# A change to a kernel

A Trainium2 kernel in raw Bass. Each change is traced through the code before it is run; then its result is given, and at the end why.

## The inputs

From the reference program:

~~~python
kernel_name = 'mk_perceiver_d2_seqx_r4_f1c90a'
~~~

The reference program's inputs, by name, type and shape:

~~~text
x: float32 [8, 64, 512]
ctx_1024: float32 [8, 1601, 256]
mask_BxS2_bf1: bool [8, 1601]
L0_xattn_Wq: float32 [512, 512]
L0_xattn_bq: float32 [512]
L0_xattn_Wk: float32 [256, 512]
L0_xattn_bk: float32 [512]
L0_xattn_Wv: float32 [256, 512]
L0_xattn_bv: float32 [512]
L0_xattn_Wkv_dca: float32 [256, 1024]
L0_xattn_bkv_dca: float32 [1024]
L0_xattn_qn_w: float32 [32]
L0_xattn_qn_b: float32 [32]
L0_xattn_kn_w: float32 [32]
L0_xattn_kn_b: float32 [32]
L0_xattn_kn_dca_w: float32 [32]
L0_xattn_kn_dca_b: float32 [32]
L0_xattn_Wo: float32 [512, 512]
L0_xattn_bo: float32 [512]
L0_attn_W_Q: float32 [16, 128, 512]
L0_attn_W_K: float32 [16, 128, 512]
L0_attn_W_V: float32 [16, 128, 512]
L0_attn_W_O: float32 [16, 512, 128]
L0_ffn_gate_w: float32 [8, 512]
L0_ffn_w_up: float32 [1408, 512]
L0_ffn_w_gate: float32 [1408, 512]
L0_ffn_w_down: float32 [512, 1408]
L0_ffn_up_A: float32 [8, 16, 512]
L0_ffn_up_B: float32 [8, 1408, 16]
L0_ffn_gate_A: float32 [8, 16, 512]
L0_ffn_gate_B: float32 [8, 1408, 16]
L0_ffn_down_A: float32 [8, 16, 1408]
L0_ffn_down_B: float32 [8, 512, 16]
L1_xattn_Wq: float32 [512, 2048]
L1_xattn_Wk: float32 [256, 1024]
L1_xattn_Wv: float32 [256, 1024]
L1_xattn_Wo: float32 [2048, 512]
L1_attn_w_qkv: float32 [2560, 512]
L1_attn_w_o: float32 [512, 2048]
L1_ffn_w_up: float32 [1024, 512]
L1_ffn_w_down: float32 [512, 1024]
~~~

## The kernel

This version passes the check below. Parts that the changes do not touch are left out, as marked.

~~~python
from contextlib import ExitStack
import numpy as np
import concourse.bass as bass
import concourse.mybir as mybir
F32 = mybir.dt.float32
F32R = mybir.dt.float32r
BF16 = mybir.dt.bfloat16
U8 = mybir.dt.uint8
U32 = mybir.dt.uint32
ALU = mybir.AluOpType
ACT = mybir.ActivationFunctionType
AX = mybir.AxisListType
P = 128
B, S, D = 8, 64, 512
T = B * S // P
DC = D // P
KEYS, DKV = 1601, 256
CC = DKV // P
# ... lines 19 to 24 left out
class Stage:
    held = []
    def __init__(self, nc, name):
        self.nc, self.name, self.stack = nc, name, ExitStack()
    def __enter__(self):
        return self
    def __exit__(self, *exc):
        return self.stack.__exit__(*exc)
    def sb(self, name, shape, dt=F32):
        return self.stack.enter_context(self.nc.sbuf_tensor(f"{self.name}_{name}", shape, dt))
    def psum(self):
        return self.stack.enter_context(self.nc.psum_tensor(f"{self.name}_ps", [P, 8, BANK], F32))
    def sem(self, name):
        Stage.held.append(self.nc.alloc_semaphore(f"{self.name}_{name}"))
        return Stage.held[-1]
# ... lines 40 to 53 left out
        self.steps, self.part, self.place, self.counts = steps, None, {}, {}
    def begin(self, part):
        self.part = part
# ... lines 57 to 65 left out
def split(v, hi, lo, exact):
    return v.tensor_tensor(lo, exact, hi.bitcast(F32), ALU.subtract)
def matmul3(pe, out, lhs, rhs, start, stop, **kw):
    pe.matmul(out, lhs[0], rhs[0], start=start, stop=False, **kw)
    pe.matmul(out, lhs[0], rhs[1], start=False, stop=False, **kw)
    return pe.matmul(out, lhs[1], rhs[0], start=False, stop=stop, **kw)
class Link:
    def __init__(self, st, name):
        self.sem, self.n = st.sem(name), 0
# ... lines 75 to 83 left out
    def __init__(self, st, c, ps, banks=(0, 1), transposed=True, apart=False):
        self.c, self.ps, self.banks, self.transposed, self.apart = c, ps, banks, transposed, apart
# ... lines 86 to 134 left out
    def __init__(self, st, c, ps, banks, xT, apart=False):
        super().__init__(st, c, ps, banks, apart=apart)
# ... lines 137 to 182 left out
        loaded = st.sem("loaded")
        with nc.Block() as block:
            @block.sync
            def _(sp):
                sp.dma_start(c.X[:, :, :], x.rearrange("b s d -> (b s) d").rearrange("(t p) d -> p t d", p=P)
                             ).then_inc(loaded, 16)
                sp.dma_start(c.ident[:, :], c.tables["identity"]).then_inc(loaded, 16)
                sp.wait_ge(loaded, 32)
            @block.vector
            def _(v):
                v.memset(c.minus_half[:, :], -0.5)
# ... lines 194 to 198 left out
            def _(sp):
                sp.dma_start(out.rearrange("b s d -> (b s) d").rearrange("(t p) d -> p t d", p=P), c.X[:, :, :]
                             ).then_inc(stored, 16)
                sp.wait_ge(stored, 16)
class SmallSoftmax:
    def __init__(self, st, scale, mask, groups=T, keys=P):
# ... lines 205 to 249 left out
KT = FULL + 1
QK_EPS = 1e-6
SCALE0 = HD0 ** -0.5
TILES = 2 * KT
# ... lines 254 to 269 left out
        ps = st.psum()
# ... lines 271 to 277 left out
        wo, bo = c.xn, st.sb("bo", [P, D])
        wo_loaded = st.sem("wo_loaded")
# ... lines 280 to 322 left out
        projected = st.sem("projected")
# ... lines 324 to 342 left out
            def _(sp):
                def load(sem, dst, src):
                    sp.dma_start(dst, src).then_inc(sem, 16)
                load(loaded_wq, wq[:, :, :], d["L0_xattn_Wq"].rearrange("(c p) n -> p c n", p=P))
                load(loaded_bq, bq[:, :], row(d["L0_xattn_bq"]).partition_broadcast(P))
                load(loaded_w, wraw[0][:, :, :], d["L0_xattn_Wk"].rearrange("(c p) n -> p c n", p=P))
                load(loaded_w, wraw[1][:, :, :], d["L0_xattn_Wv"].rearrange("(c p) n -> p c n", p=P))
                load(loaded_w, braw[:, 0:D], row(d["L0_xattn_bk"]).partition_broadcast(P))
                load(loaded_w, braw[:, D:2 * D], row(d["L0_xattn_bv"]).partition_broadcast(P))
                for b in range(B):
                    load(loaded_side, yside[b * DCA:(b + 1) * DCA, :], d["ctx_1024"][b, MAIN0:KEYS, :])
                load(loaded_side, wside[:, :, :], d["L0_xattn_Wkv_dca"].rearrange("(c p) n -> p c n", p=P))
                load(loaded_side, bside[:, :], row(d["L0_xattn_bkv_dca"][0:D]).partition_broadcast(P))
                for j in range(4):
                    rows = slice(32 * j, 32 * j + 32)
                    for tile, w, bias in ((qn, d["L0_xattn_qn_w"], d["L0_xattn_qn_b"]), (kn, d["L0_xattn_kn_w"], d["L0_xattn_kn_b"]),
                                          (sn, d["L0_xattn_kn_dca_w"], d["L0_xattn_kn_dca_b"])):
                        for i, a in enumerate((w, bias)):
                            sp.dma_start(tile[rows, i:i + 1], a.rearrange("(p a) -> p a", a=1)).then_inc(loaded_m, 16)
                sp.dma_start(mask[:, :], c.tables["side_mask"]).then_inc(loaded_mask, 16)
                load_context(sp, d["ctx_1024"][0])
# ... lines 364 to 576 left out
def x0_main_attention(nc, c, d, ps, qT, wkv, bk, kn, ctxT, y, load_context, y_loaded, load_output):
    with Stage(nc, "x0b") as st:
# ... lines 579 to 584 left out
        yT = [st.sb(f"yT{i}", [P, CC, MAIN0 + 1], F32R) for i in range(2)]
# ... lines 586 to 639 left out
        k_done, sq_done, w_made, w_done, rstd_done = (st.sem("k_done"), st.sem("sq_done"), st.sem("w_made"),
                                                      st.sem("w_done"), st.sem("rstd_done"))
        w_kept, w_turned = st.sem("w_kept"), st.sem("w_turned")
        v_done, q_placed = st.sem("v_done"), st.sem("q_placed")
        begun, scored, kept, max_done = st.sem("begun"), st.sem("scored"), st.sem("kept"), st.sem("max_done")
# ... lines 645 to 661 left out
        with nc.Block() as block:
            @block.sync
            def _(sp):
                for b in range(1, B):
                    sp.wait_ge(y_done, 8 * b)
                    load_context(sp, d["ctx_1024"][b])
                load_output(sp)
# ... lines 669 to 847 left out
                steps(lambda e: deviations(0, e[1], e[2]) if e[0] == "T" else None, step)
            @block.vector
            def _(v):
# ... lines 851 to 867 left out
                def take(seq, e):
                    bank, nth = place[seq, e]
                    if e[0] == "Y":
# ... lines 871 to 873 left out
                        hi, lo = (a[:, ch, t0 * P:t0 * P + n] for a in yT)
# ... lines 875 to 1048 left out
def x0_output(nc, c, d, ps, ctxT, wo, bo, wo_loaded):
    with Stage(nc, "x0c") as st:
        projected, biased = st.sem("projected"), st.sem("biased")
        with nc.Block() as block:
            @block.tensor
            def _(pe):
                pe.wait_ge(wo_loaded, 32)
                for t in range(T):
                    for g in range(HG0):
                        mm = pe.matmul(ps[:, t, :], ctxT[:, g, t * P:(t + 1) * P], wo[:, g, :],
                                       start=(g == 0), stop=(g == HG0 - 1))
                    mm.then_inc(projected, 1)
            @block.vector
            def _(v):
                v.wait_ge(wo_loaded, 32)
                for t in range(T):
                    v.tensor_tensor(c.X[:, t, :], c.X[:, t, :], bo[:, :], ALU.add).then_inc(biased, 1)
                for t in range(T):
                    v.wait_ge(biased, t + 1)
                    v.wait_ge(projected, t + 1)
                    v.tensor_tensor(c.X[:, t, :], c.X[:, t, :], ps[:, t, :], ALU.add)
HA, HDA = 16, 128
def self_attention_0(nc, c, d):
    with Stage(nc, "a0") as st:
        ps = st.psum()
        wn = [[st.sb(f"wn{u}{k}", [P, D]) for k in range(3)] for u in range(2)]
        won = [st.sb(f"won{u}", [P, DC, P]) for u in range(2)]
        split_pair = lambda name, shape: [st.sb(f"{name}{i}", shape, F32R) for i in ("hi", "lo")]
# ... lines 1077 to 1080 left out
        zT = [split_pair(f"zT{u}", [P, 2, T // 2, P]) for u in range(2)]
# ... lines 1082 to 1094 left out
        z_hi, z_done = st.sem("z_hi"), st.sem("z_done")
        projected, apart = st.sem("projected"), st.sem("apart")
# ... lines 1097 to 1113 left out
        for part in ("prologue", "body", "last"):
# ... lines 1115 to 1138 left out
        with nc.Block() as block:
            @block.sync
            def _(sp):
                def load_qkv(u, h):
                    for k, w in enumerate(sources):
                        sp.dma_start(wn[u][k][:, :], w[h].rearrange("a e d -> (a e) d")).then_inc(wn_loaded[u], 16)
                def load_out(u, h):
                    sp.dma_start(won[u][:, :, :], d["L0_attn_W_O"][h].rearrange("a (t p) e -> p (a t) e", p=P)
                                 ).then_inc(won_loaded[u], 16)
                for u in range(2):
                    load_qkv(u, slice(u, u + 1))
                    load_out(u, slice(u, u + 1))
                    sp.dma_start(causal[S * u:S * u + S, :], c.tables["causal"][S * u:S * u + S, S * u:S * u + S]
                                 ).then_inc(mask_loaded, 16)
                with sp.Fori(0, HA // 2 - 1) as i:
                    for u in range(2):
                        sp.wait_ge(wT_done, 3 * (2 * i + u) + 3)
                        load_qkv(u, bass.ds(2 * i + u + 2, 1))
                        sp.wait_ge(wo_done, 2 * i + u + 1)
                        load_out(u, bass.ds(2 * i + u + 2, 1))
            @block.gpsimd
            def _(g):
                ln.gpsimd(g)
            @block.tensor
            def _(pe):
                pe.sem_inc(sm.probs_flipped, 2)
                pe.sem_inc(sm.masked, 2)
                def body(part, i, first):
                    for off, op, k in plan(part):
# ... lines 1168 to 1209 left out
                        if op == "F":
                            pe.wait_ge(sm.probs_ready, h + 1)
                            tiles = sm.probs[u][:, :, :].rearrange("p t k -> p (t k)")
# ... lines 1213 to 1242 left out
            def _(act):
                def body(part, i, first):
                    for off, op, k in plan(part):
# ... lines 1246 to 1254 left out
                        if op == "W":
                            hi = wvT[0][:, :, u, :] if k == 2 else wT[u][k][0][:, :, :]
# ... lines 1257 to 1278 left out
            def _(v):
# ... lines 1280 to 1284 left out
                def body(part, i, first):
                    for off, op, k in plan(part):
# ... lines 1287 to 1298 left out
                        if op in "WG":
                            src, done = wait_full(v, part, i, (off, op, k))
                            src = src.rearrange("p (j e) -> p j e", j=DC)
                            if op == "W":
                                v.wait_ge(wT_hi, 3 * h + (k + 1))
                                hi, lo = [a[:, :, u, :] for a in wvT] if k == 2 else [a[:, :, :] for a in wT[u][k]]
                            else:
                                v.wait_ge(wo_hi, h + 1)
                                hi, lo = [a[:, :].rearrange("p (j e) -> p j e", j=DC) for a in woT[u]]
# ... lines 1308 to 1324 left out
        ps = st.psum()
# ... lines 1326 to 1332 left out
def ffn_routing(nc, c, d, ps, cb, mk, a0, ad, bdT):
    with Stage(nc, "fr") as st:
# ... lines 1335 to 1345 left out
        pair = st.sb("pair", [P, 2, T, 2])
# ... lines 1347 to 1350 left out
        loaded, loaded_b = st.sem("loaded"), st.sem("loaded_b")
# ... lines 1352 to 1361 left out
            def _(sp):
                for dst, src in ((gw[:, :], d["L0_ffn_gate_w"]), (pick[:, :, :], c.tables["pick"]), (expert[:, :], c.tables["expert"]),
                                 (an[0][:, :], d["L0_ffn_up_A"].rearrange("e r d -> (e r) d")),
                                 (an[1][:, :], d["L0_ffn_gate_A"].rearrange("e r d -> (e r) d"))):
                    sp.dma_start(dst, src).then_inc(loaded, 16)
                for t in range(DC):
                    sp.dma_start(bdn[:, t, :].rearrange("p (e r) -> p e r", e=E),
                                 d["L0_ffn_down_B"][:, t * P:(t + 1) * P, :].rearrange("e p r -> p e r")
                                 ).then_inc(loaded_b, 16)
            @block.gpsimd
            def _(g):
                ln.gpsimd(g)
# ... lines 1374 to 1416 left out
            def _(act):
                act.wait_ge(gw_flipped, 1)
                act.activation(gwT[:, :, :], ps[:, 2, 0:DC * E].rearrange("p (j e) -> p j e", j=DC), ACT.Copy
                               ).then_inc(gw_done, 1)
                for k in range(2):
                    act.wait_ge(an_flipped, k + 1)
                    act.activation(aT[k][:, :, :].rearrange("p j e -> p (j e)"), ps[:, 3 + k, :], ACT.Copy
                                   ).then_inc(aT_done, 1)
                act.wait_ge(bd_flipped, 1)
                act.activation(bdT[:, :], ps[:, 5, :], ACT.Copy).then_inc(bd_flipped, 1)
                ln.scalar(act)
                act.wait_ge(exp_in, 1)
                act.activation(pairT[:, 0, :], pairT[:, 0, :], ACT.Exp).then_inc(exp_out, 1)
# ... lines 1430 to 1467 left out
def ffn_hidden(nc, c, d, ps, cb, mk, a0, ad, bdT):
    with Stage(nc, "fh") as st:
        split_pair = lambda name, shape: [st.sb(f"{name}{i}", shape, F32R) for i in ("hi", "lo")]
# ... lines 1471 to 1482 left out
        both = [st.sb(f"both{u}", [P, B * S]) for u in range(2)]
# ... lines 1484 to 1486 left out
        loaded = [st.sem(f"loaded{u}") for u in range(2)]
        loaded_d = [st.sem(f"loaded_d{u}") for u in range(2)]
        x_hi, x_done = st.sem("x_hi"), st.sem("x_done")
        w_hi, w_done = st.sem("w_hi"), st.sem("w_done")
# ... lines 1491 to 1496 left out
        projected = st.sem("projected")
# ... lines 1498 to 1502 left out
        U, G, LOW = ps[:, 2, :], ps[:, 3, :], (ps[:, 4, :], ps[:, 5, :])
# ... lines 1504 to 1516 left out
        for part in ("prologue", "body", "last"):
# ... lines 1518 to 1541 left out
        with nc.Block() as block:
# ... lines 1543 to 1570 left out
            def _(pe):
# ... lines 1572 to 1575 left out
                def body(part, i, first):
                    for off, op, k in plan(part):
# ... lines 1578 to 1592 left out
                        if op in "UG":
# ... lines 1594 to 1601 left out
                            if k == 0 and m == 0:
                                pe.wait_ge(w_done, 3 * h + 3)
# ... lines 1604 to 1613 left out
                for t in range(T):
# ... lines 1615 to 1621 left out
                    pe.matmul(bank, low[0][:, cols], bdT[:, :], start=False, stop=True).then_inc(projected, 1)
            @block.scalar
            def _(act):
# ... lines 1625 to 1631 left out
                def body(part, i, first):
                    for off, op, k in plan(part):
# ... lines 1634 to 1636 left out
                        if op == "w":
                            act.activation(wT[u][k][0][:, :], src, ACT.Copy).then_inc(w_hi, 1)
                        if op == "l":
                            act.activation(adT[u][:, :], src[:, 2 * P:3 * P], ACT.Copy).then_inc(w_hi, 1)
                            act.activation(bT[u][0][:, :], src[:, 0:2 * P], ACT.Copy).then_inc(w_hi, 1)
# ... lines 1642 to 1650 left out
            def _(g_):
                def body(part, i, first):
                    for off, op, k in plan(part):
                        u, h = (off + 1) % 2, first + off
                        if op == "G" and k == 1:
                            hi, lo = (a[:, bass.ds(h, 1), :].rearrange("p a n -> p (a n)") for a in mixed)
                            g_.wait_ge(both_done, h + 1)
                            g_.sem_inc(apart, 1)
                            g_.tensor_copy(hi, both[u][:, :]).then_inc(mixed_hi, 1)
                            g_.wait_ge(mixed_hi, h + 1)
                            g_.sem_inc(apart, 1)
                            split(g_, hi, lo, both[u][:, :]).then_inc(mixed_done, 1)
                steps(g_, body)
            @block.vector
            def _(v):
# ... lines 1666 to 1670 left out
                for n, (exact, (hi, lo)) in enumerate(parts):
                    v.wait_ge(x_hi, n + 1)
                    split(v, hi, lo, exact).then_inc(x_done, 1)
                v.wait_ge(x_done, DC + 4)
                def body(part, i, first):
                    for off, op, k in plan(part):
                        u, h = (off + 1) % 2, first + off
                        if op in "wld":
                            src, done = wait_full(v, part, i, (off, op.upper(), k))
                            if op == "d":
                                v.wait_ge(wd_hi, h + 1)
                                hi, lo = (a[:, bass.ds(h, 1), :].rearrange("p a n -> p (a n)") for a in wdT)
                            elif op == "w":
                                v.wait_ge(w_hi, 4 * h + (k + 1))
                                hi, lo = (a[:, :] for a in wT[u][k])
                            else:
                                v.wait_ge(w_hi, 4 * h + 4)
                                hi, lo = (a[:, :] for a in bT[u])
                            split(v, hi, lo, src[:, 0:2 * P] if op == "l" else src).then_inc(done, 1)
                            wait_copied(v, part, i, (off, op.upper(), k))
                            v.sem_inc(wd_done if op == "d" else w_done, 1)
                        if op == "G":
                            v.wait_ge(silu_done, 2 * h + k + 3)
                            v.wait_ge(g_ready, 2 * h + k + 1)
                            v.tensor_tensor(prod[k], silu[k], G, ALU.mult).then_inc(prod_done, 1)
                            v.wait_ge(prod_done, 2 * h + k + 3)
                            v.tensor_tensor(ch[u][k], prod[k], cb[k][:, :], ALU.mult).then_inc(ch_done, 1)
                            if k == 1:
# ... lines 1699 to 1702 left out
                                v.tensor_tensor(both[u][:, :], ch[u][0], ch[u][1], ALU.add
# ... lines 1704 to 1710 left out
                v.tensor_tensor(low[0][:, :], low[0][:, :], low[1][:, :], ALU.add).then_inc(low_done, 1)
                for t in range(T):
                    v.wait_ge(projected, t + 1)
                    v.tensor_tensor(c.X[:, t, :], c.X[:, t, :], ps[:, (2, 3, 6, 7)[t], :], ALU.add)
H1, HD1, KV1 = 16, 128, 8
PAIRS1 = H1 // 2
# ... lines 1717 to 1722 stand in the diff
        qz = st.sb("qz", [P, H1, B * S])
        wkT = st.sb("wkT", [P, KV1, CC * P])
        y = st.sb("y", [P, KT, DKV])
# ... lines 1726 to 1728 left out
        def load_context(sp, row, j):
            t0, n = QUADS1[j]
            if n > 1:
                sp.dma_start(y[:, t0:t0 + n, :], row[t0 * P:(t0 + n) * P].rearrange("(t p) n -> p t n", p=P)
                             ).then_inc(y_loaded[j], 16)
            else:
# ... lines 1735 to 1741 stand in the diff
        wq = st.sb("wq", [P, DC, H1 * HD1])
        w2 = [st.sb(f"wq{i}", [P, DC, H1 * HD1], F32R) for i in ("hi", "lo")]
        xT = [st.sb(f"xT{i}", [P, DC, B * S], F32R) for i in ("hi", "lo")]
        ln = NormSplit(st, c, ps, (0, 1, 6, 7), xT)
        wk = st.sb("wk", [P, CC, KV1 * HD1])
        w_hi, w_done, first_done = st.sem("w_hi"), st.sem("w_done"), st.sem("first_done")
        wq_loaded, wk_loaded = [st.sem(f"wq_loaded{i}") for i in range(PARTS)], st.sem("wk_loaded")
        mask_cleared = st.sem("mask_cleared")
        part = lambda i: slice(i * H1 * HD1 // PARTS, (i + 1) * H1 * HD1 // PARTS)
        flips = [Bank(st, ps, 2 + i, 0) for i in range(2)]
        q_banks = [Bank(st, ps, 4 + i, 0) for i in range(2)]
        with nc.Block() as block:
            @block.sync
            def _(sp):
                for i in range(PARTS):
                    sp.dma_start(wq[:, :, part(i)], d["L1_xattn_Wq"][:, part(i)].rearrange("(c p) n -> p c n", p=P)
                                 ).then_inc(wq_loaded[i], 16)
                    if i == 0:
                        sp.dma_start(wk[:, :, :], d["L1_xattn_Wk"].rearrange("(c p) n -> p c n", p=P)).then_inc(wk_loaded, 16)
                for j in range(len(QUADS1)):
                    load_context(sp, d["ctx_1024"][0], j)
                sp.wait_ge(mask_cleared, 1)
                for b in range(B):
                    keys = d["mask_BxS2_bf1"][b:b + 1, :]
                    sp.dma_start(mask8[KT * b:KT * b + FULL, :], keys[:, 0:FULL * P].rearrange("a (t p) -> (a t) p", p=P)
                                 ).then_inc(mask_loaded, 16)
                    sp.dma_start(mask8[KT * b + FULL:KT * b + KT, 0:TAIL1], keys[:, FULL * P:KEYS]).then_inc(mask_loaded, 16)
            @block.gpsimd
            def _(g):
                ln.gpsimd(g)
                g.wait_ge(w_hi, 1)
                split(g, w2[0][:, :, part(0)], w2[1][:, :, part(0)], wq[:, :, part(0)]).then_inc(first_done, 1)
                g.memset(mask8[:, :], 0).then_inc(mask_cleared, 1)
            @block.tensor
            def _(pe):
# ... lines 1777 to 1786 left out
                for h in range(H1):
# ... lines 1788 to 1790 left out
                    else:
                        pe.wait_ge(w_done, h // 2)
                    for j in range(DC):
                        mm = matmul3(pe, out, [a[:, j, h * P:(h + 1) * P] for a in w2], [a[:, j, :] for a in xT],
# ... lines 1795 to 1797 left out
            def _(act):
                for bank in (*flips, *q_banks):
                    act.sem_inc(bank.free, 1)
                def high(i):
                    act.wait_ge(wq_loaded[i], 16)
                    act.activation(w2[0][:, :, part(i)], wq[:, :, part(i)], ACT.Copy).then_inc(w_hi, 1)
                high(0)
                ln.scalar(act)
                high(1)
                for f in range(KV1 // 2):
                    src = flips[f % 2].wait_full(act, 0, f // 2)
                    act.activation(wkT[:, 2 * f:2 * f + 2, :].rearrange("p m n -> p (m n)"), src, ACT.Copy
                                   ).then_inc(flips[f % 2].free, 1)
                for h in range(H1):
                    if h % 2 == 0 and h < H1 - 4:
                        high(h // 2 + 2)
                    src = q_banks[h % 2].wait_full(act, 0, h // 2)
                    act.activation(qz[:, h, :], src, ACT.Copy).then_inc(q_banks[h % 2].free, 1)
            @block.vector
            def _(v):
                ln.vector(v)
                ln.vector_low(v)
                for i in range(1, PARTS):
                    v.wait_ge(w_hi, i + 1)
                    split(v, w2[0][:, :, part(i)], w2[1][:, :, part(i)], wq[:, :, part(i)]).then_inc(w_done, 1)
def x1_attention(nc, c, d, ps, qz, wkT, y, mask8, load_context, y_loaded, mask_loaded):
    with Stage(nc, "x1b") as st:
        LIFE, LAG_SUB, LAG_HI, LAG_LO, LAG_PV = 17, 14, 15, 16, 17
        SLOTS = LIFE + 1
        COLS = H1 * S // 2
        yv = [st.sb(f"yv{i}", [P, KT, DKV], F32R) for i in range(2)]
        yT = [st.sb(f"yT{i}", [P, CC, KEYS], F32R) for i in range(2)]
        qy = [st.sb(f"qy{i}", [P, CC, H1 * S], F32R) for i in range(2)]
        ring = st.sb("ring", [P, SLOTS, COLS])
        p2 = [st.sb(f"p{i}", [P, 4, COLS], F32R) for i in ("hi", "lo")]
        out_sb = st.sb("out_sb", [P, CC, COLS])
        py = st.sb("py", [P, CC, COLS])
        maskT = st.sb("maskT", [P, KT * B])
        keymask = st.sb("keymask", [P, KT])
        rowmax = st.sb("rowmax", [P, 2, 4])
        inverse = st.sb("inverse", [P, 2, 4])
        wv = c.xn[:, :, :].rearrange("p t n -> p (t n)").rearrange("p (k n) -> p k n", k=CC)
# ... lines 1840 to 1845 stand in the diff
        HERE = {1: ("Y", 2, 0), 3: ("Y", 2, 1), 5: ("Y", 3, 0), 6: ("Y", 3, 1), 7: ("Q", 1, 0), 8: ("Q", 1, 1)}
# ... lines 1847 to 1852 stand in the diff
            if n in AHEAD and part != "last":
                return 1, AHEAD[n], PIECES + list(AHEAD).index(n)
            return None
        def piece_parts(kind, i, ch):
            if kind == "Q":
                return [a[:, ch, COLS * i:COLS * (i + 1)] for a in qy]
            t0, n = QUADS1[i]
            return [a[:, ch, t0 * P:t0 * P + (n * P if n > 1 else TAIL1)] for a in yT]
# ... lines 1861 to 1865 left out
        piece_full, piece_hi, piece_done = st.sem("piece_full"), st.sem("piece_hi"), st.sem("piece_done")
        yv_hi, yv_done = st.sem("yv_hi"), st.sem("yv_done")
        scored, max_done, kept = st.sem("scored"), st.sem("max_done"), st.sem("kept")
        shifted, exp_done, summed = st.sem("shifted"), st.sem("exp_done"), st.sem("summed")
        p_hi, p_done, pv_done = st.sem("p_hi"), st.sem("p_done"), st.sem("pv_done")
        max_flipped, rowmax_done = st.sem("max_flipped"), st.sem("rowmax_done")
# ... lines 1872 to 1877 stand in the diff
            for n in range(TILES):
                step("first", 0, 0, n)
# ... lines 1880 to 1883 left out
            for n in range(TILES + 22):
                step("last", B - 1, (B - 1) % 2, n)
        with nc.Block() as block:
            @block.sync
            def _(sp):
                sp.dma_start(wv, d["L1_xattn_Wv"].rearrange("(c p) n -> p c n", p=P)).then_inc(wv_loaded, 16)
                with sp.Fori(0, B - 1) as b:
                    sp.wait_ge(piece_done, PIECES * b + (PIECES - 2))
# ... lines 1892 to 1897 stand in the diff
                    out = ps[:, YQ_BANK + ch, :]
                    if not (isinstance(number, int) and number < 2):
                        pe.wait_ge(piece_done, number - 1)
# ... lines 1901 to 1907 left out
                    else:
                        for h in range(4 * i, 4 * i + 4):
                            mm = pe.matmul(out[:, (h % 4) * P:(h % 4 + 1) * P], wkT[:, h, ch * P:(ch + 1) * P],
                                           qz[:, 2 * h:2 * h + 2, bass.ds(seq * S, S)], start=True, stop=True)
# ... lines 1912 to 1915 left out
                pe.transpose(ps[:, X_BANK, 0:KT * B], mask_rows[0:KT * B, :], c.ident[0:KT * B, 0:KT * B]
                             ).then_inc(mask_flipped, 1)
# ... lines 1918 to 1923 stand in the diff
                        pe.wait_ge(rowmax_done, 2 * seq + f + 1)
                        if not (part == "first" and f == 0):
# ... lines 1926 to 1931 left out
                    if f is not None:
                        pe.wait_ge(summed, (KT - 1) * (2 * seq + f + 1))
                        pe.wait_ge(rowmax_done, 2 * B if part == "last" and f == 1 else 2 * seq + f + 2)
# ... lines 1935 to 1944 left out
                    if n < TILES:
# ... lines 1946 to 1948 left out
                        if needed:
                            pe.wait_ge(piece_done, PIECES * seq + needed)
                        if not (part == "first" and n < 2):
                            pe.wait_ge(kept, TILES * seq + (n - 1))
                        for ch in range(CC):
                            mm = matmul3(pe, ps[0:m, S_BANK + n % 2, :], [a[:, ch, kt * P:kt * P + m] for a in yT],
                                         [a[:, ch, COLS * half:COLS * (half + 1)] for a in qy],
# ... lines 1956 to 1958 left out
                    if f is not None:
                        pe.wait_ge(max_done, (KT - 1) * (2 * seq + f + 1))
                        pe.wait_ge(out_done, 2 * seq + f + 1)
# ... lines 1962 to 1965 left out
                    if t is not None:
# ... lines 1967 to 1969 left out
                        if half == 0:
                            pe.wait_ge(yv_done, KT * (seq if t >= 0 else seq - 1) + (kt + 1))
# ... lines 1972 to 1977 left out
                        mm.then_inc(pv_done, 1)
                    made = piece_at(part, n)
# ... lines 1980 to 1985 stand in the diff
                        if part == "first":
                            pe.wait_ge(wv_loaded, 16)
                        for i in range(4):
                            pair = 4 * (f % 2) + i
                            for ch in range(CC):
                                mm = pe.matmul(ps[:, X_BANK, i * P:(i + 1) * P], wv[:, ch, pair * P:(pair + 1) * P],
# ... lines 1992 to 1997 stand in the diff
                    t = lagged(part, n, LAG_SUB)
                    if t is not None and t % KT:
# ... lines 2000 to 2002 left out
                        if kt == 1:
                            g_.wait_ge(sum_flipped, 2 * seq + t // KT + 1)
                            old = ring[0:m, key_slot(par, t - 1, LIFE), :]
                        else:
                            g_.wait_ge(summed, (KT - 1) * (2 * seq + t // KT) + (kt - 1))
                        g_.wait_ge(exp_done, TILES * seq + (t + 1))
                        g_.sem_inc(apart, 1)
                        g_.tensor_tensor(total[half][0:m, :], old, src, ALU.add).then_inc(summed, 1)
                    kt = n - SPLIT_FROM
                    if 0 <= kt < KT:
                        m = size(kt)
# ... lines 2014 to 2019 stand in the diff
                v.wait_ge(mask_loaded, 2 * B * 16)
                v.tensor_scalar(mask_rows[0:KT * B, :], mask8[:, :], 1.0, BIG, ALU.subtract, ALU.mult).then_inc(mask_ready, 1)
                v.wait_ge(mask_flipped, 1)
                v.tensor_copy(maskT[:, :], ps[:, X_BANK, 0:KT * B]).then_inc(ready, 1)
                def low_piece(kind, i, ch, number):
                    hi, lo = piece_parts(kind, i, ch)
                    v.wait_ge(piece_hi, number + 1)
                    split(v, hi, lo, ps[:, YQ_BANK + ch, 0:piece_width(kind, i)]).then_inc(piece_done, 1)
                for number, (kind, i, ch) in enumerate(AHEAD.values()):
                    low_piece(kind, i, ch, number)
                def step(part, seq, par, n):
                    t = lagged(part, n, LAG_LO)
                    if t is not None:
# ... lines 2033 to 2035 left out
                        split(v, p2[0][0:m, slot, :], p2[1][0:m, slot, :], ring[0:m, key_slot(par, t, LIFE), :]
                              ).then_inc(p_done, 1)
                    t = lagged(part, n, LAG_SUB)
                    if t is not None:
# ... lines 2040 to 2043 left out
                        v.wait_ge(kept, TILES * seq + (t + 1))
                        v.tensor_tensor(slot, slot, ps[0:m, M_BANK, :], ALU.subtract).then_inc(shifted, 1)
                    f = half_at(part, n, 28)
                    if f is not None:
                        inv = inverse[:, f % 2, :]
                        v.wait_ge(sum_flipped, 2 * seq + f + 3)
                        v.tensor_reduce(inv, four(ps[:, X_BANK, :]), AX.X, ALU.add).then_inc(rowsum_done, 1)
# ... lines 2051 to 2056 left out
                    if made:
                        low_piece(*made[1], PIECES * seq + made[2])
                    if n < TILES and n % KT:
# ... lines 2060 to 2062 left out
                        if kt == 1:
                            v.wait_ge(kept, TILES * seq + n)
# ... lines 2065 to 2070 left out
                        v.scalar_tensor_tensor(run[half][0:m, :], ps[0:m, S_BANK + n % 2, :], keymask[0:m, kt:kt + 1],
                                               old, ALU.add, ALU.max).then_inc(max_done, 1)
                    f = half_at(part, n, 13)
                    if f is not None:
                        v.wait_ge(max_flipped, 2 * seq + f + 1)
                        v.tensor_reduce(rowmax[:, f % 2, :], four(ps[:, X_BANK, :]), AX.X, ALU.max).then_inc(rowmax_done, 1)
                    f = half_at(part, n, 30)
                    if f is not None:
                        v.wait_ge(sum_spread, 2 * seq + f + 1)
                        v.wait_ge(out_full, 2 * seq + f + 1)
# ... lines 2081 to 2093 stand in the diff
                act.wait_ge(ready, 1)
                set_keymask(slice(0, KT))
                for number, (kind, i, ch) in enumerate(AHEAD.values()):
                    high_piece(kind, i, ch, number)
                def step(part, seq, par, n):
# ... lines 2099 to 2106 left out
                    if made:
                        high_piece(*made[1], PIECES * seq + made[2])
# ... lines 2109 to 2123 left out
                    if n < TILES:
# ... lines 2125 to 2136 left out
                        act.activation(ring[0:m, key_slot(par, n, LIFE), :], ps[0:m, S_BANK + n % 2, :], ACT.Identity,
                                       bias=keymask[0:m, kt:kt + 1]).then_inc(kept, 1)
                    if n == TILES - 1 and part != "last":
                        act.wait_ge(max_done, (KT - 1) * (2 * seq + 2))
                        act.wait_ge(kept, TILES * seq + TILES)
# ... lines 2142 to 2151 left out
                    f = half_at(part, n, 34)
                    if f is not None:
                        act.wait_ge(out_full, 2 * seq + f + 2)
# ... lines 2155 to 2209 stand in the diff
    with Stage(nc, "a1") as st:
        ps = st.psum()
        split_pair = lambda name, shape: [st.sb(f"{name}{i}", shape, F32R) for i in ("hi", "lo")]
# ... lines 2213 to 2215 left out
        wT = [split_pair(f"wT{u}", [P, DC * P]) for u in range(2)]
        woT = [split_pair(f"woT{u}", [P, D]) for u in range(2)]
        wkT = split_pair("wkT", [P, DC, 2, HDR])
        wvT = st.sb("wvT", [P, DC, HDR])
        xT = split_pair("xT", [P, DC, B * S])
        zT = [split_pair(f"zT{u}", [P, 2, T // 2, P]) for u in range(2)]
# ... lines 2222 to 2240 left out
        z_hi, z_done = st.sem("z_hi"), st.sem("z_done")
# ... lines 2242 to 2246 left out
        projected = st.sem("projected")
        full = [st.sem(f"full{i}") for i in range(4)]
        free = [st.sem(f"free{i}") for i in range(4)]
        def window(off, text):
            return [(off + {"W": 1, "Q": 1, "A": 1, "F": -1, "V": -1, "O": -2}.get(w[0], 0), w[0], int(w[1:] or 0))
                    for w in text.split()]
        HEAD = "W R0 F0 F1 O G S Q N V C"
        INNER = "W R0 F0 F1 O G S Q N V"
        TAIL = "W R0 A0 F0 F1 O G A1 S"
        PAIRS = KVR * PAIRSR
        STEPS = KVR - 1
        def plan(part):
            if part == "prologue":
                return (window(1, "A0 L A1 W X") + window(2, "B") + window(1, "Q") + window(2, "R1 W R0 G S C Q N")
                        + window(3, "W R0 F0 F1 G S Q N V"))
# ... lines 2262 to 2267 left out
        for part in ("prologue", "body", "last"):
# ... lines 2269 to 2296 left out
        with nc.Block() as block:
# ... lines 2298 to 2336 left out
            def _(g_):
                ln.gpsimd(g_)
                g_.wait_ge(tables_loaded, 80)
                def body(part, i, first):
                    for off, op, k in plan(part):
                        if op != "R":
                            continue
                        n = rotation_no(part, i, off, k)
                        src = plain[2 if k else off % 2]
                        g_.wait_ge(plain_done, n + 1)
                        first_query = k == 0 and (off + 2) % PAIRSR == 0
                        g_.wait_ge(rotated, n if first_query else n + 1)
                        g_.sem_inc(apart, 1)
                        g_.tensor_tensor(straight[k][:, :], src[:, :], cosine[:, :], ALU.mult).then_inc(straight_done, 1)
                steps(g_, body)
                gpsimd_after(g_)
            @block.tensor
            def _(pe):
                pe.sem_inc(sm.probs_flipped, 2)
                pe.sem_inc(sm.masked, 2)
                def body(part, i, first):
                    for off, op, k in plan(part):
# ... lines 2359 to 2432 left out
                        if op == "V":
                            used = [sched.find(part, i, name)[0] for name in fills(off, op, k)]
# ... lines 2435 to 2464 left out
            def _(act):
                def body(part, i, first):
                    for off, op, k in plan(part):
# ... lines 2468 to 2489 left out
                        if op == "A":
                            both = src[:, 0:DC * HDR].rearrange("p (j n) -> p j n", n=HDR)
# ... lines 2492 to 2510 left out
            def _(v):
# ... lines 2512 to 2515 left out
                def body(part, i, first):
                    for off, op, k in plan(part):
# ... lines 2518 to 2537 left out
                        if op == "A":
                            if k == 0:
                                src, done = wait_full(v, part, i, (off, op, k))
                                v.wait_ge(kv_hi, 2 * g + 2)
                                both = src[:, 0:DC * HDR].rearrange("p (j n) -> p j n", n=HDR)
# ... lines 2543 to 2570 left out
def self_attention_1_and_ffn(nc, c, d):
    with Stage(nc, "fw") as st:
# ... lines 2573 to 2577 left out
        loaded, hada_loaded = [st.sem(f"loaded{k}") for k in range(2)], st.sem("hada_loaded")
# ... lines 2579 to 2601 left out
def ternary_ffn(nc, c, d, wn, signed, wsum, loaded, signs_done, sums_done, low):
    with Stage(nc, "tf") as st:
        ps = st.psum()
# ... lines 2605 to 2610 left out
        xT = [st.sb(f"xT{i}", [P, DC, B * S], F32R) for i in ("hi", "lo")]
# ... lines 2612 to 2615 left out
        hT = [st.sb(f"hT{i}", [P, 8, P], F32R) for i in ("hi", "lo")]
# ... lines 2617 to 2628 left out
        both = lambda ap: ap.rearrange("p a n -> p (a n)")
# ... lines 2630 to 2635 left out
            def _(g):
                ln.gpsimd(g)
                for t in range(T):
                    rows = slice(t * P, (t + 1) * P)
                    g.wait_ge(x_hi, t + 1)
                    split(g, xT[0][:, :, rows], xT[1][:, :, rows], c.xT[:, :, rows]).then_inc(x_done, 1)
# ... lines 2642 to 2852 left out
        self.X = sb("X", [P, T, D])
# ... lines 2854 to 2888 left out
~~~

## The check

Each version is built for the chip and then run in the instruction-level simulator with its race detector on. The run must end, and the outputs must be finite and agree with the reference within bounds. A version can fail by a data race, a semaphore race, a deadlock, NaN or inf, wrong values, a read of memory that it has not written, or a refusal by the build. The simulator fills memory that was never written with NaN and refuses most reads of bytes that still belong to an earlier tile.

## Change 1, to the kernel above

~~~diff
--- before.py
+++ after.py
@@ -1717,6 +1717,8 @@
 SCALE1 = HD1 ** -0.5
 TAIL1 = KEYS - FULL * P
 QUADS1 = [(0, 4), (4, 4), (8, 4), (FULL, 1)]
+OUT_PAIR = 2
+OUT_BANKS = (0, 1, 5, 6)
 def cross_attention_1(nc, c, d):
     with Stage(nc, "x1") as st:
         ps = st.psum()
@@ -1735,7 +1737,6 @@
                 sp.dma_start(y[0:TAIL1, FULL, :], row[FULL * P:KEYS]).then_inc(y_loaded[j], 16)
         x1_queries(nc, c, d, ps, qz, wkT, mask8, load_context, mask_loaded)
         x1_attention(nc, c, d, ps, qz, wkT, y, mask8, load_context, y_loaded, mask_loaded)
-        x1_output(nc, c, d, ps, qz)
 def x1_queries(nc, c, d, ps, qz, wkT, mask8, load_context, mask_loaded):
     PARTS = H1 // 2
     with Stage(nc, "x1a") as st:
@@ -1840,6 +1841,11 @@
         run = [c.xT[:, f, :] for f in range(2)]
         total = [c.xT[:, 2 + f, :] for f in range(2)]
         mask_rows = ring[:, 0, 0:P]
+        pair = lambda ap: ap.rearrange("p (h n) -> p h n", h=OUT_PAIR)
+        tiles = OUT_PAIR * D // DKV
+        wo = [pair(y[:, tiles * i:tiles * (i + 1), :].rearrange("p t n -> p (t n)")) for i in range(3)]
+        w2 = [[pair(a[:, 0, 0:OUT_PAIR * D]) for a in both] for both in (qy, yT)]
+        z2 = [[pair(a[:, 1, 0:OUT_PAIR * B * S]) for a in both] for both in (qy, yT)]
         S_BANK, O_BANK, M_BANK, YQ_BANK, X_BANK = 0, 2, 4, 5, 7
         size = lambda kt: P if kt < FULL else TAIL1
         four = lambda ap: ap.rearrange("p (t n) -> p t n", t=4)
@@ -1847,6 +1853,7 @@
         AHEAD = {14: ("Q", 0, 0), 16: ("Q", 0, 1), 19: ("Y", 0, 0), 20: ("Y", 0, 1), 21: ("Y", 1, 0), 22: ("Y", 1, 1)}
         PIECES = len(HERE) + len(AHEAD)
         SPLIT_FROM = 5
+        W_AT, Z_AT, NEXT_AT = TILES + 1, TILES + 10, TILES + 17
         def piece_at(part, n):
             if n in HERE:
                 return 0, HERE[n], len(AHEAD) + list(HERE).index(n)
@@ -1872,6 +1879,9 @@
         max_spread = st.sem("max_spread")
         sum_flipped, rowsum_done = st.sem("sum_flipped"), st.sem("rowsum_done")
         sum_spread, out_kept = st.sem("sum_spread"), st.sem("out_kept")
+        wo_loaded = [st.sem(f"wo_loaded{i}") for i in range(H1 // OUT_PAIR)]
+        w_hi, w_done, z_hi, z_done = st.sem("w_hi"), st.sem("w_done"), st.sem("z_hi"), st.sem("z_done")
+        used, projected = st.sem("used"), st.sem("projected")
         normed, out_full, out_done = st.sem("normed"), st.sem("out_full"), st.sem("out_done")
         apart = st.sem("apart")
         def steps(eng, step):
@@ -1892,6 +1902,13 @@
                     for j in range(len(QUADS1)):
                         sp.wait_ge(yv_done, KT * b + (min(4 * j + 4, KT)))
                         load_context(sp, d["ctx_1024"][bass.ds(b + 1, 1)].rearrange("a k n -> (a k) n"), j)
+                sp.wait_ge(piece_done, PIECES * B)
+                sp.wait_ge(yv_done, KT * B)
+                for i in range(H1 // OUT_PAIR):
+                    if i >= len(wo):
+                        sp.wait_ge(w_done, i - len(wo) + 1)
+                    sp.dma_start(wo[i % len(wo)], d["L1_xattn_Wo"][i * OUT_PAIR * P:(i + 1) * OUT_PAIR * P, :]
+                                 .rearrange("(h p) n -> p h n", p=P)).then_inc(wo_loaded[i], 16)
             @block.tensor
             def _(pe):
                 def make_piece(seq, kind, i, ch, number):
@@ -1918,6 +1935,21 @@
                 pe.wait_ge(ready, 1)
                 for number, (kind, i, ch) in enumerate(AHEAD.values()):
                     make_piece(0, kind, i, ch, number)
+                def make_output(i):
+                    pe.wait_ge(w_done, i + 1)
+                    pe.wait_ge(z_done, i + 1)
+                    if i == 0:
+                        pe.wait_ge(kept, TILES * B)
+                    last = i == H1 // OUT_PAIR - 1
+                    for t in range(T):
+                        for j in range(OUT_PAIR):
+                            mm = matmul3(pe, ps[:, OUT_BANKS[t], :], [a[:, j, t * P:(t + 1) * P] for a in z2[i % 2]],
+                                         [a[:, j, :] for a in w2[i % 2]], start=(i == 0 and j == 0),
+                                         stop=(last and j == OUT_PAIR - 1))
+                        if last:
+                            mm.then_inc(projected, 1)
+                    if not last:
+                        mm.then_inc(used, 1)
                 def step(part, seq, par, n):
                     f = half_at(part, n, 14)
                     if f is not None:
@@ -1980,6 +2012,8 @@
                     if made:
                         ahead, (kind, i, ch), number = made
                         make_piece(seq + ahead, kind, i, ch, PIECES * seq + number)
+                    if part == "last" and n == TILES + 19:
+                        make_output(0)
                     f = half_at(part, n, 33)
                     if f is not None:
                         pe.wait_ge(normed, 2 * (2 * seq + f) + 2)
@@ -1992,6 +2026,8 @@
                                                py[:, ch, i * P:(i + 1) * P], start=(ch == 0), stop=(ch == CC - 1))
                         mm.then_inc(out_full, 1)
                 steps(pe, step)
+                for i in range(1, H1 // OUT_PAIR):
+                    make_output(i)
             @block.gpsimd
             def _(g_):
                 def step(part, seq, par, n):
@@ -2014,6 +2050,12 @@
                         hi, lo = (a[0:m, kt, :] for a in yv)
                         g_.wait_ge(yv_hi, KT * seq + (kt + 1))
                         split(g_, hi, lo, y[0:m, kt, :]).then_inc(yv_done, 1)
+                    if part == "last" and n == W_AT:
+                        g_.wait_ge(w_hi, 1)
+                        split(g_, *w2[0], wo[0]).then_inc(w_done, 1)
+                    if part == "last" and n == TILES + 16:
+                        g_.wait_ge(z_hi, 1)
+                        split(g_, *z2[0], qz[:, 0:OUT_PAIR, :]).then_inc(z_done, 1)
                 steps(g_, step)
             @block.vector
             def _(v):
@@ -2081,13 +2123,30 @@
                         for ch in range(CC):
                             v.wait_ge(out_kept, 2 * (2 * seq + f) + (ch + 1))
                             v.tensor_tensor(py[:, ch, :], out_sb[:, ch, :], ps[:, X_BANK, :], ALU.mult).then_inc(normed, 1)
+                    if part == "last" and n == NEXT_AT:
+                        low_parts(1)
+                def low_parts(i):
+                    v.wait_ge(z_hi, i + 1)
+                    split(v, *z2[i % 2], qz[:, OUT_PAIR * i:OUT_PAIR * (i + 1), :]).then_inc(z_done, 1)
+                    v.wait_ge(w_hi, i + 1)
+                    split(v, *w2[i % 2], wo[i % len(wo)]).then_inc(w_done, 1)
                 steps(v, step)
+                for i in range(2, H1 // OUT_PAIR):
+                    low_parts(i)
+                for t in range(T):
+                    v.wait_ge(projected, t + 1)
+                    v.tensor_tensor(c.X[:, t, :], c.X[:, t, :], ps[:, OUT_BANKS[t], :], ALU.add)
             @block.scalar
             def _(act):
                 def high_piece(kind, i, ch, number):
                     act.wait_ge(piece_full, number + 1)
                     act.activation(piece_parts(kind, i, ch)[0], ps[:, YQ_BANK + ch, 0:piece_width(kind, i)], ACT.Copy
                                    ).then_inc(piece_hi, 1)
+                def high_weights(i):
+                    act.wait_ge(wo_loaded[i], 16)
+                    act.activation(w2[i % 2][0], wo[i % len(wo)], ACT.Copy).then_inc(w_hi, 1)
+                def high_rows(i):
+                    act.activation(z2[i % 2][0], qz[:, OUT_PAIR * i:OUT_PAIR * (i + 1), :], ACT.Copy).then_inc(z_hi, 1)
                 def set_keymask(b):
                     act.activation(keymask[:, :], maskT[:, b], ACT.Copy).then_inc(keymask_set, 1)
                 act.sem_inc(out_done, 2)
@@ -2155,55 +2214,20 @@
                         heads = slice(8 * (f % 2), 8 * (f % 2) + 8)
                         act.activation(qz[:, heads, bass.ds((seq if f >= 0 else seq - 1) * S, S)],
                                        ps[:, X_BANK, :].rearrange("p (h s) -> p h s", s=S), ACT.Copy).then_inc(out_done, 1)
+                    if part == "last" and n == W_AT:
+                        high_weights(0)
+                    if part == "last" and n == Z_AT:
+                        act.wait_ge(out_done, 2 * B + 1)
+                        high_rows(0)
+                    if part == "last" and n == NEXT_AT:
+                        high_rows(1)
+                        high_weights(1)
                 steps(act, step)
-def x1_output(nc, c, d, ps, zT):
-    with Stage(nc, "x1c") as st:
-        G = 2
-        split_pair = lambda name, shape: [st.sb(f"{name}{i}", shape, F32R) for i in ("hi", "lo")]
-        wo = [st.sb(f"wo{i}", [P, G, D]) for i in range(H1 // G)]
-        w2 = [split_pair(f"w{u}", [P, G, D]) for u in range(2)]
-        z2 = [split_pair(f"z{u}", [P, G, B * S]) for u in range(2)]
-        loaded, projected = [st.sem(f"loaded{i}") for i in range(H1 // G)], st.sem("projected")
-        w_hi, z_hi, w_done, z_done = st.sem("w_hi"), st.sem("z_hi"), st.sem("w_done"), st.sem("z_done")
-        used = st.sem("used")
-        with nc.Block() as block:
-            @block.sync
-            def _(sp):
-                for i in range(H1 // G):
-                    sp.dma_start(wo[i][:, :, :], d["L1_xattn_Wo"][i * G * P:(i + 1) * G * P, :]
-                                 .rearrange("(h p) n -> p h n", p=P)).then_inc(loaded[i], 16)
-            @block.tensor
-            def _(pe):
-                for i in range(H1 // G):
-                    pe.wait_ge(w_done, i + 1)
-                    pe.wait_ge(z_done, i + 1)
-                    for t in range(T):
-                        for j in range(G):
-                            h = G * i + j
-                            mm = matmul3(pe, ps[:, t, :], [a[:, j, t * P:(t + 1) * P] for a in z2[i % 2]],
-                                         [a[:, j, :] for a in w2[i % 2]], start=(h == 0), stop=(h == H1 - 1))
-                        if i == H1 // G - 1:
-                            mm.then_inc(projected, 1)
-                    if i < H1 // G - 1:
-                        mm.then_inc(used, 1)
-            @block.scalar
-            def _(act):
-                for i in range(H1 // G):
-                    if i >= 2:
-                        act.wait_ge(used, i - 1)
-                    act.activation(z2[i % 2][0][:, :, :], zT[:, G * i:G * i + G, :], ACT.Copy).then_inc(z_hi, 1)
-                    act.wait_ge(loaded[i], 16)
-                    act.activation(w2[i % 2][0][:, :, :], wo[i][:, :, :], ACT.Copy).then_inc(w_hi, 1)
-            @block.vector
-            def _(v):
-                for i in range(H1 // G):
-                    v.wait_ge(z_hi, i + 1)
-                    split(v, z2[i % 2][0][:, :, :], z2[i % 2][1][:, :, :], zT[:, G * i:G * i + G, :]).then_inc(z_done, 1)
-                    v.wait_ge(w_hi, i + 1)
-                    split(v, w2[i % 2][0][:, :, :], w2[i % 2][1][:, :, :], wo[i][:, :, :]).then_inc(w_done, 1)
-                for t in range(T):
-                    v.wait_ge(projected, t + 1)
-                    v.tensor_tensor(c.X[:, t, :], c.X[:, t, :], ps[:, t, :], ALU.add)
+                act.wait_ge(out_done, 2 * B + 2)
+                for i in range(2, H1 // OUT_PAIR):
+                    act.wait_ge(used, i - 1)
+                    high_rows(i)
+                    high_weights(i)
 HR, KVR, HDR = 32, 4, 64
 PAIRSR = HR // KVR // 2
 def self_attention_1(nc, c, d, load_after, gpsimd_after, scalar_after):
~~~

### Trace

1. Hunks in order.
 - `OUT_PAIR = 2` and `OUT_BANKS = (0, 1, 5, 6)` are new, and the call to `x1_output` goes.
 - Views `wo` (3 slots over `y`), `w2` and `z2` (over `qy`, `yT`) are added, with `W_AT`, `Z_AT`, `NEXT_AT`.
 - New semaphores are `wo_loaded[8]`, `w_hi`, `w_done`, `z_hi`, `z_done`, `used`, `projected`.
 - Sync loads the `Wo` pairs. PE gets `make_output`.
 - GpSimd splits pair 0. Vector splits pairs 1 to 7 and adds into `c.X`. Scalar makes the high parts.
 - The old `x1_output` stage is removed.

2. Shapes. 1601 keys with `FULL, 1` as the last quad give KT = 13, TILES = 26, TAIL1 = 65. `tiles` = 2·512/256 = 4, so `wo` covers `y[:, 0:4]`, `4:8`, `8:12`, each 1024 elements viewed as [128, 2, 512]. `w2` takes channel 0 and `z2` channel 1. `qy` has 1024 columns per channel and `yT` 1601, so 1024 fits both. All operands are SBUF, so GpSimd may take them. No tile grows.

3. Do the `Wo` loads overwrite `y` while it is read? Pieces total 6 + 8·6 + 7·6 = 96 = `PIECES * B`, and sync waits for that count, so the PE reads of `y` are done. It also waits `yv_done` 104, after which the high and low copies of `y` are done. Slot reuse at i = 3 waits `w_done` 1, i = 4 waits 2. These rest on `w_done` counting pairs in order; step 6 tests that.

4. Is `qy` still read by scores when `high_weights(0)` writes it? Scalar does this at n = 27, after its `kept` activation of tile 25, which reads the finished score from PSUM. The wait itself is in left-out lines, but that activation consumes the matmul that last read `qy` and `yT`. Pair 1 goes into `yT` at n = 43, later still.

5. Is `qz` final when `high_rows(0)` reads heads 0 and 1? `out_done` starts at 2 and gains 1 per half: 16 halves, final value 18. `act.wait_ge(out_done, 2 * B + 1)` = 17 means 15 halves, the fifteenth being half 0 of batch 7, heads 0 to 7. That store is at n = 34 and the wait at n = 36, so Scalar has already issued it. Half 1 falls at n = 47, the last step (TILES + 22 = 48 steps). Pairs 2 onwards wait for 18. Heads 8 to 15 are first read at i = 4, which is covered.

6. `w_done` has two incrementers: GpSimd for pair 0 at n = 27, Vector for pair 1 at n = 43. Can Vector's come first? GpSimd's queue is FIFO, and its `summed` additions run to t = 25 at n = 39, behind the weight split. PE waits `summed` for the last half, then flips the totals. Vector at n = 41 waits `v.wait_ge(sum_flipped, 2 * seq + f + 3)` and at n = 43 waits `sum_spread`, both downstream of that flip. So pair 0's `w_done` precedes pair 1's, and a value of 1 means pair 0.

7. The same question for `z_done`. GpSimd at n = TILES + 16 = 42 runs `g_.wait_ge(z_hi, 1)` and `split(g_, *z2[0], qz[:, 0:OUT_PAIR, :]).then_inc(z_done, 1)`. That is its last printed instruction; its last sum was at n = 39, before it. Vector at n = 43 runs `low_parts(1)`: `v.wait_ge(z_hi, 2)` and `split(v, *z2[1], ...).then_inc(z_done, 1)`. What would hold Vector until GpSimd's split has finished?
 - `z_hi` 2 comes from Scalar's `high_rows(1)` at n = 43. The added Scalar code between Z_AT and NEXT_AT waits on no GpSimd result, and `z_done` is new and waited on only by PE.
 - Vector's own waits at n = 43 (`sum_spread`, `out_full`, `out_kept`) reach GpSimd only through `summed`, which stops before the z split.
 - PE does not relay it either. `make_output(0)` at n = 45 is the waiter, and Vector's n = 43 work does not follow it.
 Nothing orders the two increments.

8. Consequence. PE runs `pe.wait_ge(z_done, 1)` in `make_output(0)`. Either GpSimd's increment or Vector's pair-1 increment can meet it. If Vector's meets it, PE may read `z2[0][1]`, the low half in `qy`, while GpSimd still writes it. Does another wait in `make_output(0)` close this? `w_done` 1 is GpSimd's earlier instruction and `kept` 208 is Scalar's, so neither does. The Trainium skill's overview says the engines run in parallel and synchronise only through semaphores. In ordinary timing GpSimd probably wins, since Vector has a chain of PE and Scalar work before n = 43, but that is a margin and not an order.

9. Banks. `make_output(0)` writes 0, 1, 5, 6. Scalar's reads of 0 and 1 end at `kept` 208. Vector's maximum reads end before PE's maximum flip, which waits `max_done`. Banks 5 and 6 were last read by pieces whose `piece_done` the scores needed. X_BANK 7 and banks 2 to 4 are untouched. Each output bank has one group, started at i = 0, j = 0, so no group clears another's bits.

10. Deadlock. PE at n = 45 needs Scalar's n = 36 and GpSimd's n = 42, which need PE's n = 33 at most. Vector's normed multiplications at n = 43 precede `low_parts(1)`, so PE's n = 46 is fed. Then `used` 1 to 6 releases Scalar's pairs 2 to 7. `used` counts 7 and `projected` 4. No cycle appears.

11. Later reuse. Pair 2 writes `z2[0]` high after `used` 1, and Vector its low part after `z_hi` 3. From i = 1 on, `z_done` 2 requires both early increments, so only the first wait is ambiguous.

12. Weighing. Loads, aliasing, banks and counts hold. The fault is `z_done`, shared by GpSimd and Vector with no order between the first two increments, while `w_done` is saved by the `summed` chain. Values would likely be right in simulated timing, so a check of orderings should speak first, and it should name the wait that different increments can meet. An unordered read of `z2[0]` is the second form of the same fault.

Verdict before the run: it fails with a semaphore race (chance of passing: 14 in 100).

### Result

The version failed with a semaphore race.

~~~text
SemaphoreRace: DVE (I-21485) increments semaphore 171:x1b_z_done from 1 to 2 and is not ordered after PE (I-19164)'s wait for it >= 1, which can be met by Pool (I-20154) (incremented it to 1) and also by this update: on hardware the wait may pass after either.
~~~

## Trying a fix

Step 7 found it: Pool I-20154 is pair 0's `z_done`, DVE I-21485 is `low_parts(1)`, PE I-19164 is the `z_done` wait in `make_output(0)`. Vector must follow Pool's increment; `w_done`, shared likewise, gets the same explicit order.

~~~diff
--- before.py
+++ after.py
@@ -2127,4 +2127,7 @@
                         low_parts(1)
                 def low_parts(i):
+                    if i == 1:
+                        v.wait_ge(w_done, 1)
+                        v.wait_ge(z_done, 1)
                     v.wait_ge(z_hi, i + 1)
                     split(v, *z2[i % 2], qz[:, OUT_PAIR * i:OUT_PAIR * (i + 1), :]).then_inc(z_done, 1)
~~~

Vector's first increments of both semaphores now follow Pool's, the ones that PE's waits, and Sync's first `w_done` wait, count. The new waits could only deadlock if Pool's split at n = 42 needed Vector's n = 43; it needs Scalar's n = 39 and work before it. No count or memory changes. The remaining risk is a second fault in `x1b` or in left-out lines after it, hidden because the run stopped here. Chance of passing: 84 in 100.

The patched version passed the check.

The run confirms that ordering Vector's first increments after Pool's clears the message, in simulation; the patched version was not run on a chip. The `z_done` wait cures the fault. The `w_done` wait shares the run, so it is not proven needed, and step 6 already derived that order. Given up is the overlap of Vector's pair-1 splits with GpSimd's z split. None of the other semaphores that the change adds is incremented by two engines: `w_hi` and `z_hi` are Scalar's alone, `used` and `projected` are PE's, and each `wo_loaded` belongs to one load.

## Why change 1 failed

An increment that could meet a wait in place of one that it counted is safe only when ordered after that wait or after the increments it counted. The message reports that Vector's increment is not ordered after PE's wait and can itself meet it; the Trainium skill's overview adds that engines synchronise only through semaphores. In the removed `x1_output`, Vector alone incremented both done semaphores. On a chip, Vector arriving first would let PE read the low half of `z2[0]` while GpSimd still writes it, though Vector's longer chain makes that unlikely; not run.

The trace in hindsight. Steps 7 and 8 decided it. Three sentences of the trace are too strong. Step 7 says that Vector's waits reach GpSimd "only through `summed`": PE also waits for GpSimd's `yv_done` earlier in its queue, but those splits end at n = 17, before the z split, so the finding stands. Step 11's "`z_done` 2 requires both early increments" holds only if pair 0 met the first wait: if Vector met it, pairs 1 and 2 could make the count 2, though pair 1 would still be ready for i = 1. Step 10's "PE's n = 33 at most" is too low: `p2` has four slots and `LAG_HI` is 15, so Scalar's high part of tile 21 at n = 36 has to follow PE's read of tile 17 at n = 34. The wait itself is in left-out lines, and such reads come before n = 45, so step 10 still finds no cycle. The recounts hold: TILES 26, PIECES 12 and 96 in all, `kept` 208, `out_done` 17 and 18, n = 42 and 43 for the two z splits. Step 6 tested ordering against the other increment, not against PE's wait at n = 45; that is enough for a count of 1 to mean pair 0. The message does not test it, since Vector increments `z_done` before `w_done`. Steps 4 and 10 leaned partly on left-out waits. The patched version settles banks, aliasing and deadlock for the simulator, as it differs from the failing version only by two waits of Vector before pair 1.

To carry over. When a change lets more than one engine increment a semaphore, check for each wait on it every increment that the wait is not meant to count. If such an increment can meet the wait in place of one that it counts, and is ordered neither after the wait nor after the increments that the wait counts, the count does not identify the item.
